# A change to a kernel

A Trainium2 kernel in raw Bass. Each change is traced through the code before it is run; then its result is given, and at the end why.

## The inputs

The reference program's inputs, by name, type and shape:

~~~text
x: float32 [16, 128, 512]
ctx_2048: float32 [16, 128, 512]
mask_BxS2_ik0: int32 [16, 128]
mask_Bx1xSxS2_ff0: float32 [16, 1, 128, 128]
L0_xattn_Wg: float32 [64, 128]
L0_xattn_bg: float32 [64]
L0_xattn_Wtheta: float32 [64, 128]
L0_xattn_btheta: float32 [64]
L0_xattn_Wphi: float32 [64, 128]
L0_xattn_bphi: float32 [64]
L0_xattn_Wz: float32 [128, 64]
L0_xattn_bz: float32 [128]
L0_xattn_gamma: float32 [128]
L0_xattn_beta: float32 [128]
L1_xattn_q_w: float32 [512, 512]
L1_xattn_q_b: float32 [512]
L1_xattn_kv_w: float32 [512, 1024]
L1_xattn_kv_b: float32 [1024]
L1_xattn_out_w: float32 [512, 512]
L1_xattn_out_b: float32 [512]
L1_xattn_postnorm_w: float32 [512]
L1_xattn_mlp_w1: float32 [512, 2048]
L1_xattn_mlp_b1: float32 [2048]
L1_xattn_mlp_w2: float32 [2048, 512]
L1_xattn_mlp_b2: float32 [512]
L2_xattn_ln1_w: float32 [512]
L2_xattn_ln1_b: float32 [512]
L2_xattn_ln2_w: float32 [512]
L2_xattn_ln2_b: float32 [512]
L2_xattn_maa_x: float32 [512]
L2_xattn_maa_w1: float32 [512, 160]
L2_xattn_maa_w2: float32 [5, 32, 512]
L2_xattn_maa_stack: float32 [1, 5, 512]
L2_xattn_time_decay: float32 [512]
L2_xattn_td_w1: float32 [512, 64]
L2_xattn_td_w2: float32 [64, 512]
L2_xattn_u: float32 [32, 16, 1]
L2_xattn_Wr: float32 [512, 512]
L2_xattn_Wk: float32 [512, 512]
L2_xattn_Wv: float32 [512, 512]
L2_xattn_Wg: float32 [512, 512]
L2_xattn_Wo: float32 [512, 512]
L2_xattn_gn_w: float32 [512]
L2_xattn_gn_b: float32 [512]
L2_xattn_ffn_maa_k: float32 [512]
L2_xattn_ffn_maa_r: float32 [512]
L2_xattn_Wfk: float32 [512, 512]
L2_xattn_Wfr: float32 [512, 512]
L2_xattn_Wfv: float32 [512, 512]
L3_xattn_Wq: float32 [512, 512]
L3_xattn_bq: float32 [512]
L3_xattn_Wk: float32 [512, 128]
L3_xattn_bk: float32 [128]
L3_xattn_Wv: float32 [512, 128]
L3_xattn_bv: float32 [128]
L3_xattn_Wo: float32 [512, 512]
L3_xattn_bo: float32 [512]
L3_xattn_gamma: float32 [512]
L3_xattn_beta: float32 [512]
~~~

## The kernel

This version passes the check below. Parts that the changes do not touch are left out, as marked.

~~~python
from contextlib import ExitStack
import concourse.bass as bass
from concourse import mybir
F32 = mybir.dt.float32
F32R = mybir.dt.float32r
I32 = mybir.dt.int32
ALU = mybir.AluOpType
ACT = mybir.ActivationFunctionType
AX = mybir.AxisListType
B = 16
P = 128
D = 512
NC = D // P
# ... lines 14 to 16 left out
H2, D2 = 32, 16
# ... lines 18 to 32 left out
        self.ready, self.free, self.banks, self.per_batch = ready, free, banks, per_batch
# ... lines 34 to 43 left out
        self.bank = self.banks[self.n % len(self.banks)]
# ... lines 45 to 64 left out
        self.ready, self.free, self.bank, self.front, self.loop = ready, free, bank, front, loop
# ... lines 66 to 71 left out
        self.ready, self.free, self.bank = lane.ready, lane.free, lane.bank
        self.claim, self.made, self.read = before + 1, before + 1, before + 2
def layer0(nc, a, PS, sem, C, cols, rows, rows1, ident, hsum, halfs, s_const, s_ident, bn, load_x1, load_ctx1, l0_out,
           weights1, s_w1, ctxT, s_ctx):
    stats, mv, bnt, s_bnv = bn
    with ExitStack() as ctx:
# ... lines 78 to 105 left out
        S = {k: (sem(f"l0_{k}_psum_ready"), sem(f"l0_{k}_psum_free")) for k in rings}
        def ring(k):
            return Ring(*S[k], *rings[k])
        with nc.Block() as block:
            @block.sync
            def _(sp):
# ... lines 112 to 115 left out
                for n in range(2):
                    sp.dma_start(w0[:, n * P:(n + 1) * P].rearrange("p (two o) -> p two o", two=2),
                                 a["w0"][:, n, :].unsqueeze(1).to_broadcast([P, 2, CI])).then_inc(s_w0, 16)
# ... lines 119 to 123 left out
                sp.dma_start(rows[:, :, :], a["rows"].unsqueeze(0).to_broadcast([P, len(ROWS) - ROWS1, D])).then_inc(s_hsum, 16)
                sp.dma_start(rows1[:, :, :], a["rows1"].unsqueeze(0).to_broadcast([P, ROWS1, D])).then_inc(s_hsum, 16)
# ... lines 126 to 392 left out
def layer1(nc, a, PS, sem, C, R, cols_of, ident, halfs, bn_scale, bn_shift, bn, inputs, load_x, load_ctx, loaded, l1_out,
# ... lines 394 to 409 left out
    with ExitStack() as ctx:
# ... lines 411 to 473 left out
        S = {k: (sem(f"l1_{k}_psum_ready"), sem(f"l1_{k}_psum_free")) for k in rings}
# ... lines 475 to 489 left out
        with nc.Block() as block:
# ... lines 491 to 619 left out
            def _(pe):
# ... lines 621 to 625 left out
                def claim(u):
                    pe.wait_ge(u.free, u.claim)
                    return PS[u.bank]
# ... lines 629 to 827 left out
            def _(act):
# ... lines 829 to 839 left out
                def made(u):
                    act.wait_ge(u.ready, u.made)
                    return PS[u.bank]
# ... lines 843 to 852 left out
                def copy_q(i):
                    u = slot(i, "q")
                    ps = made(u)
                    for c in range(NC):
                        ac = nc.scalar.activation(qT[:, c, :], ps[:, c * P:(c + 1) * P], ACT.Identity, bias=C("q_b", c))
                    ac.then_inc(u.free, 1)
                def copy_k(i, half):
                    u = slot(i, f"k{half}")
                    ps = made(u)
                    for e in range(2):
                        c = 2 * half + e
                        ac = nc.scalar.activation(kT[:, c, :], ps[:, e * 256:(e + 1) * 256], ACT.Identity, bias=C("k_b", c))
                    ac.then_inc(u.free, 1)
# ... lines 866 to 869 left out
                def gelu(i, j):
                    u = slot(i + 1, f"h{j}")
                    ps = made(u)
                    for f in range(4):
                        ac = nc.scalar.activation(gT[:, 4 * j + f, :], ps[:, f * P:(f + 1) * P], ACT.Gelu_apprx_tanh,
                                                  bias=C("b1", 4 * j + f))
                    ac.then_inc(u.free, 1)
                def exps(i, g):
                    act.wait_ge(SR.free, SR.read(i, g + 1))
                    for h in pair(g):
                        ac = nc.scalar.activation(probs[:, h, :], probs[:, h, :], ACT.Exp, bias=nmax[:, h:h + 1],
                                                  scale=-1.0, accum_out=rsum[:, h:h + 1])
                    ac.then_inc(s_exp, 1)
# ... lines 883 to 925 left out
                def first_copy(k):
                    act.wait_ge(s_turn0, k + 1)
                    for e in range(2):
                        h = HH + 2 * k + e
                        ac = nc.scalar.activation(probsT[:, :, :, h, :], PS[k][:, 2 * e * P:(2 * e + 2) * P]
                                                  .rearrange("p (n a i) -> p n a i", n=NK, i=D1), ACT.Copy)
                    ac.then_inc(s_copy0, 1)
# ... lines 933 to 952 left out
                for c in range(NC):
                    ac = nc.scalar.activation(xaT2[:, c, 1:P + 1], PS[0][:, c * P:(c + 1) * P], ACT.Identity,
                                              bias=C("ln1_b", c), scale=C("ln1_w", c))
                ac.then_inc(s_xa2, 1)
# ... lines 957 to 959 left out
            def _(dve):
                SR, O = (ring(k) for k in "so")
                dve.wait_ge(s_ones, 1)
                def batch_norm_factors():
# ... lines 964 to 967 left out
                    nc.vector.tensor_scalar(bn_scale[:, :], bnt[:, 1:2], C("bn_gamma"), None, ALU.mult).then_inc(s_bnv, 1)
# ... lines 969 to 986 left out
                def normalise(i, half):
# ... lines 988 to 991 left out
                    for k in range(HH * half, HH * half + HH, 2):
                        nc.vector.tensor_tensor(probs[:, k:k + 2, :], probs[:, k:k + 2, :],
                                                rinv[:, k:k + 2].unsqueeze(2).to_broadcast([P, 2, NK * P]), ALU.mult).then_inc(s_norm, 1)
# ... lines 995 to 1004 left out
                def attention(i):
# ... lines 1006 to 1008 left out
                    nc.vector.tensor_tensor(attnT[:, :, :], PS[b][:, :].rearrange("p (c t) -> p c t", c=NC),
                                            cols_of("v_b").unsqueeze(2).to_broadcast([P, NC, P]), ALU.add).then_inc(O.free, 1)
# ... lines 1011 to 1017 left out
                def rms_norm(i):
                    dve.wait_ge(s_ss, i + 1)
                    nc.vector.tensor_scalar(ms[:, :], ss[:, :], 1.0 / D, 1e-6, ALU.mult, ALU.add).then_inc(s_ms, 1)
                    dve.wait_ge(s_rstd, i + 1)
                    nc.vector.tensor_scalar(an[:, :], ao[:, :], rstd[:, :], None, ALU.mult).then_inc(s_an, 1)
# ... lines 1023 to 1027 left out
                def copy_normed(i):
# ... lines 1029 to 1038 left out
                    nc.vector.tensor_tensor(dst, src, w, ALU.mult).then_inc(s_nT, 1)
                def output(i):
                    u = slot(i + 1, "out")
                    dve.wait_ge(u.ready, u.made)
# ... lines 1043 to 1045 left out
                def first_norm():
# ... lines 1047 to 1053 left out
                    nc.vector.tensor_scalar(nx2[:, :], x2[:, :], mv2[:, 0:1], rstd2[:, :], ALU.subtract, ALU.mult).then_inc(s_nx1, 1)
                def first_shift():
# ... lines 1056 to 1070 left out
                    nc.vector.tensor_scalar(wvm, wvm, 1.0 / D2, None, ALU.mult).then_inc(s_wvm, 1)
# ... lines 1072 to 1127 left out
        self.ready, self.free = bank.ready, bank.free
        self.before = bank.base_free + bank.n_free
        bank.n_free += releases
        bank.n_ready += 1
        self.made = bank.base_ready + bank.n_ready
        self.done = bank.base_free + bank.n_free
        self.bank, self.at, self.psum = bank, bank.n_free, bank.psum
# ... lines 1135 to 1137 left out
        if u.bank not in last or u.at > last[u.bank].at:
# ... lines 1139 to 1142 left out
        self.psum, self.ready, self.free = psum, ready, free
# ... lines 1144 to 1152 left out
def layers23(nc, a, PS, quad, sem, C, R, CS, col_at, ident, hsum, halfs, l1_out, early, s_early, shared, s_w2,
# ... lines 1154 to 1165 left out
    with ExitStack() as ctx:
        def sb(name, shape, dt=F32):
            return ctx.enter_context(nc.sbuf_tensor(name, shape, dt))
        def flat(t):
            return t[:, :, :].rearrange("p c t -> p (c t)")
        def chunked(t):
            return t.rearrange("p (c t) -> p c t", c=NC)
        maa_w1, maa_w2, maa_w2b, td_w1, td_w2 = early
        mlp_w2, gT, latb2, xo = mlp
        W = {"Wg": sb("Wg", [P, NC, D])}
# ... lines 1176 to 1180 left out
        W |= {n: sb(n, [P, NC, D]) for n in ("Wo", "Wfk", "Wfr", "Wfv", "Wq3")}
# ... lines 1182 to 1208 left out
        dev = sb("gn_dev", [P, NC, P])
        sq = sb("gn_squares", [P, NC, P])
        gve = sb("gn_var_eps", [P, H2])
        grs = sb("gn_rstd", [P, H2])
        grr, gated, kk, nx2 = sq, sq, sq, flat(dev)
# ... lines 1214 to 1271 left out
        s_grs = sem("w_gn_rstd_ready")
        s_grr = sem("w_gn_rstd_repeated")
        s_gnorm = sem("w_gn_normed")
        s_gated = sem("w_gated_ready")
# ... lines 1276 to 1289 left out
        s_rinv = sem("a_rinv_ready")
        s_rrep = sem("a_rinv_repeated")
        s_attn = sem("a_attention_ready")
        s_attnT = sem("a_attention_bias_added")
        s_var3 = sem("b_ln_var_ready")
# ... lines 1295 to 1301 stand in the diff
        USES = {("n_xa",): (5, 1), ("p_t5",): (5, 1), ("p_t5t",): (6, 1), ("p_mix",): ("quad", RG), ("p_mix4",): ("quad", 1),
                ("p_u1",): (5, 1), ("p_w",): (7, 1), ("p_k",): (7, 1), ("p_r",): (6, 1), ("p_v",): (6, 1), ("p_g",): (7, 1),
                ("p_level", 0): ("quad", 1), ("p_level", 1): ("quad", 1), ("p_level", 2): ("quad", 1), ("p_level", 3): ("quad", 1),
                ("p_level", 4): ("quad", 1), ("p_level", 5): ("quad", 1), ("p_level", 6): ("quad", 1), ("p_s0",): (7, 1),
                ("w_var",): (7, 1), ("w_rstd",): (6, 1), ("w_out",): (5, 1), ("w_xc",): (5, 1), ("w_fk",): (5, 1), ("w_fr",): (5,
                1), ("w_fv",): (7, 1), ("a_x",): (6, 1), ("a_q",): (5, 1), ("a_kv",): (5, 1), ("a_score", 0): ("quad", RG),
                ("a_score", 1): ("quad", RG), ("a_norm",): (6, 1), ("b_out",): (7, 1)}
        ORDER = dict(
            pe=[("a_x",), ("p_t5",), ("w_var",), ("p_t5t",), ("a_kv",), ("p_mix",), ("b_out",), ("a_q",), ("w_rstd",), ("p_mix4",),
                ("p_k",), ("a_score", 0), ("p_u1",), ("p_r",), ("a_score", 1), ("p_w",), ("w_out",), ("p_level", 0), ("p_v",),
# ... lines 1312 to 1314 left out
            act=[("a_x",), ("p_t5",), ("p_t5t",), ("a_kv",), ("p_xm", 0), ("p_xm", 1), ("p_xm", 2), ("p_xm", 3), ("a_q",),
                 ("b_store",), ("p_xm", 4), ("w_rstd",), ("p_k",), ("a_exp", 1), ("p_u1",), ("a_exp", 2), ("p_r",), ("p_w",),
                 ("a_exp", 0), ("a_exp", 3), ("a_exp", 5), ("a_exp", 4), ("w_xc",), ("p_v",), ("a_exp", 7), ("p_g",), ("a_exp", 6),
                 ("w_fk",), ("w_fr",), ("a_norm",), ("n_xa",), ("p_level6",), ("a_bias",), ("p_wkv",)],
            dve=[("w_var",), ("p_s0c",), ("n_ln1",), ("p_xm", 0), ("b_out",), ("p_xm", 3), ("b_ln",), ("p_xm", 1), ("w_rstd",),
                 ("p_xm", 2), ("a_max", 3), ("a_max", 1), ("a_max", 2), ("a_max", 0), ("p_xm", 4), ("w_gate",), ("a_max", 5),
                 ("a_max", 7), ("a_max", 6), ("a_max", 4), ("p_rup", 0), ("w_out",), ("a_turn", 0), ("p_merge", 0), ("a_turn", 1),
# ... lines 1322 to 1330 left out
        HEAD = dict(
            pe=[(0, "p_t5"), (0, "p_t5t"), (0, "p_mix"), (15, "m_out", 1), (0, "p_r"), (0, "p_u1"), (0, "p_mix4"), (0, "p_k"), (0,
# ... lines 1333 to 1335 left out
                "p_mix4"), (1, "p_r"), (1, "p_w"), (2, "n_xa"), (0, "w_rstd"), (1, "p_level", 0), (1, "p_v"), (1, "p_level", 1), (0,
                "w_out"), (1, "p_level", 2), (1, "p_g"), (1, "p_level", 3), (0, "w_xc"), (2, "p_t5"), (1, "p_level", 4), (0,
                "a_kv"), (2, "p_t5t"), (1, "p_level", 5), (0, "w_fk"), (1, "p_level", 6), (0, "w_fr"), (2, "p_mix"), (0, "w_fv"),
                (1, "p_s0"), (1, "p_av"), (0, "a_x"), (2, "p_mix4"), (1, "p_av6"), (0, "a_q"), (1, "w_var"), (2, "p_u1"), (0,
                "a_score", 0), (2, "p_r"), (2, "p_w"), (1, "w_rstd"), (0, "a_score", 1), (2, "p_k"), (1, "w_out"), (3, "n_xa"), (2,
# ... lines 1341 to 1437 left out
        TAIL_BANK = {(13, ("a_x",)): 6, (15, ("p_t5",)): 5, (14, ("w_var",)): 7, (15, ("p_t5t",)): 5, (13, ("a_kv",)): 6, (12,
                     ("b_out",)): 7, (13, ("a_q",)): 5, (14, ("w_rstd",)): 6, (15, ("p_k",)): 7, (15, ("p_u1",)): 7, (15, ("p_r",)):
                     5, (15, ("p_w",)): 6, (14, ("w_out",)): 6, (15, ("p_v",)): 5, (14, ("w_xc",)): 7, (15, ("p_g",)): 6, (14,
                     ("w_fk",)): 7, (14, ("w_fr",)): 7, (14, ("w_fv",)): 7, (13, ("a_norm",)): 6, (15, ("p_s0",)): 7, (14,
                     ("a_x",)): 7, (15, ("w_var",)): 5, (14, ("a_kv",)): 5, (13, ("b_out",)): 7, (14, ("a_q",)): 6, (15,
                     ("w_rstd",)): 7, (15, ("w_out",)): 6, (15, ("w_xc",)): 6, (15, ("w_fk",)): 5, (15, ("w_fr",)): 6, (15,
# ... lines 1444 to 1450 left out
        def steps(eng, name_of, segments):
# ... lines 1452 to 1454 left out
            def step(*index):
                index = dict(zip(stages, index))
                uses = {}
                for key in ORDER["pe"]:
                    if key in USES and index[key[0][0]] is not None:
                        bank, releases = USES[key]
                        uses[key] = Use(banks[bank], releases)
# ... lines 1462 to 1465 left out
            for b, *key in HEAD["pe"]:
                key = tuple(key)
                if key in USES:
                    bank, releases = USES[key]
                    early[b + stages.index(key[0][0])][key] = Use(banks[HEAD_BANK.get((b, key), bank)], releases)
# ... lines 1471 to 1480 left out
            step(*(B - 1 - k for k in range(last + 1)))
            late = {i: {} for i in range(B, B + last)}
            for b, *key in TAIL["pe"]:
                key = tuple(key)
# ... lines 1485 to 1490 stand in the diff
                segments[name](b, late[b + stages.index(name[0])], *args)
        def products(lv):
            if lv == 0:
                return flat(w0)
# ... lines 1495 to 1501 left out
        def last_probs(k):
            t = AD[:, 8 * (k % RG):8 * (k % RG) + 8, :].rearrange("p n t -> p (n t)") if k < RG else flat(xmix[:, k - RG, :, :])
# ... lines 1504 to 1508 left out
        with nc.Block() as block:
            @block.sync
            def _(sp):
# ... lines 1512 to 1530 left out
                def w_lda(i, uses):
                    if later(i):
                        u = uses[("a_score", 1)]
                        sp.wait_ge(u.free, u.done)
                    sp.dma_start(ctxT[:, :, :], a["ctxT"][i]).then_inc(s_inA, 16)
                    sp.dma_start(mask[:, :], a["mask3"][i]).then_inc(s_inA, 16)
                def p_v(i, uses):
# ... lines 1538 to 1543 left out
                    sp.wait_ge(u.free, u.done)
# ... lines 1545 to 1566 left out
                def x_wld(i, uses):
                    sp.wait_ge(s_stored1, 16 * (B + 1))
                    for h in range(HC):
                        sp.dma_start(W["Wo"][D2 * h:D2 * (h + 1), :, :], a["Wo"][h:P:HC, :, :]).then_inc(s_w3, 16)
                    for n in ("Wfk", "Wfr", "Wfv"):
                        sp.dma_start(W[n][:, :, :], a[n]).then_inc(s_w3, 16)
# ... lines 1573 to 1575 left out
                    sp.dma_start(W["Wo3"][:, :, :], a["Wo3"]).then_inc(s_w4, 16)
# ... lines 1577 to 1579 left out
            def _(pool):
# ... lines 1581 to 1583 left out
                def x_wg(i, uses):
                    for c in range(NC):
                        nc.gpsimd.tensor_copy(W["Wg"][:, c, :].rearrange("p (m h j) -> p m h j", m=NC, j=D2),
                                              wgraw[:, c, :].rearrange("p (m j h) -> p m h j", m=NC, j=D2)).then_inc(s_wg, 1)
                def power(dst, src, n=1):
                    return nc.gpsimd.tensor_tensor(dst, src, halfs[:, 0:n], ALU.pow)
# ... lines 1590 to 1595 left out
                def n_rstd(i, uses):
                    pool.wait_ge(s_var1, i + 1)
                    power(rstd[:, :], ve[:, :]).then_inc(s_rstd1, 1)
# ... lines 1599 to 1602 left out
                def p_s0b(i, uses):
# ... lines 1604 to 1606 left out
                    nc.gpsimd.tensor_tensor(s0b[:, :, :, :], s0[:, :, :].unsqueeze(2).to_broadcast([P, NC, HC, D2]),
                                            hsum[:, :].unsqueeze(1).unsqueeze(3).to_broadcast([P, NC, HC, D2]), ALU.mult)\
                        .then_inc(s_s0b, 1)
                def p_wl(i, uses):
# ... lines 1611 to 1613 left out
                    src, at, n = flat(w0), 0, D
                    for lv in range(1, LV):
# ... lines 1616 to 1620 left out
                        nc.gpsimd.tensor_tensor(dst, pairs[:, :, 0], pairs[:, :, 1], ALU.mult).then_inc(s_wl, 1)
                        src, at = dst, at + n
                def p_ur(i, uses):
                    u = uses[("p_r",)]
                    pool.wait_ge(u.free, u.done)
# ... lines 1626 to 1628 left out
                    nc.gpsimd.tensor_tensor(rm[:, :, :].rearrange("p c (n two) -> p c n two", two=2),
                                            rT[:, :, :].rearrange("p c (n two) -> p c n two", two=2),
                                            ue[:, :, :].unsqueeze(2).to_broadcast([P, NC, HALF, 2]), ALU.mult).then_inc(s_ur, 1)
                def p_k0(i, uses):
                    u = uses[("p_k",)]
                    pool.wait_ge(u.free, u.done)
                    odd = [t[:, :, :, :].rearrange("p c (n two) e -> p c n (two e)", two=2)[:, :, :, 2:4] for t in (K0, K2)]
                    nc.gpsimd.tensor_tensor(odd[0], odd[1], CS("u").unsqueeze(2).unsqueeze(3).to_broadcast([P, NC, HALF, 2]), ALU.mult)\
                        .then_inc(s_k0, 1)
                def p_kup(i, uses, lv):
                    if lv:
                        u = uses[("p_level", lv)]
                        pool.wait_ge(u.ready, u.made)
                    else:
                        u = uses[("p_k",)]
                        pool.wait_ge(u.free, u.done)
                        pool.wait_ge(s_wl, (LV - 1) * (i + 1))
                    n = 1 << lv
                    k, ks = [t[:, :, :, :].rearrange("p c t e -> p (c t e)").rearrange("p (n two w) -> p n two w", two=2, w=2 * n)[:, :, 0, :]
                             for t in (K2, K0 if lv == 0 else K2)]
                    w = products(lv).rearrange("p (n two) -> p n two", two=2)[:, :, 1]
                    nc.gpsimd.tensor_tensor(k, ks, w.unsqueeze(2).to_broadcast([P, D // (2 * n), 2 * n]), ALU.mult)\
                        .then_inc(s_kup, 1)
# ... lines 1652 to 1663 stand in the diff
                        pool.wait_ge(s_sx2, i)
                    pool.sem_inc(s_hold, 1)
                    nc.gpsimd.tensor_copy(xcT[:, :, 0], row0[:, :]).then_inc(s_first2, 1)
                def w_rstd2(i, uses):
                    pool.wait_ge(s_var2, i + 1)
                    power(rstdb[:, :], veb[:, :]).then_inc(s_rstd2, 1)
# ... lines 1670 to 1674 left out
                def a_norm(i, uses):
# ... lines 1676 to 1681 left out
                    nc.gpsimd.tensor_copy(rrep.rearrange("p (c g d) -> p c g d", c=G3, d=D3),
                                          rinv[:, :, :].rearrange("p g c -> p c g").unsqueeze(3)
                                          .to_broadcast([P, G3, KV3, D3])).then_inc(s_rrep, 1)
                def b_rstd(i, uses):
                    pool.wait_ge(s_var3, i + 1)
                    power(lrstd[:, :], lve[:, :]).then_inc(s_rstd3, 1)
                steps(pool, "pool", dict(x_zero=x_zero, x_wg=x_wg, n_first=n_first, n_rstd=n_rstd, p_xm=p_xm, p_s0b=p_s0b, p_wl=p_wl, p_ur=p_ur, p_k0=p_k0, p_kup=p_kup,
                                         w_pow=w_pow, w_rep=w_rep, w_first=w_first, w_rstd2=w_rstd2, a_x3b=a_x3b, a_norm=a_norm,
                                         b_rstd=b_rstd))
            @block.tensor
            def _(pe):
                def m_out(i, uses, j):
# ... lines 1694 to 1700 stand in the diff
                def turn4(u, b, src):
                    claim(u)
                    for c in range(NC):
                        mm = nc.tensor.transpose(PS[b][:, c * P:(c + 1) * P], src[:, c * P:(c + 1) * P], ident[:, :])
                    mm.then_inc(u.ready, 1)
                def channel_major(u, b, w, xT):
                    claim(u)
# ... lines 1708 to 1711 left out
                def token_major(u, b, w, xT):
                    claim(u)
# ... lines 1714 to 1722 left out
                def n_xa(i, uses):
                    pe.wait_ge(s_nx1, i + 1)
                    turn4(uses[("n_xa",)], uses[("n_xa",)].psum, nx)
                def p_t5(i, uses):
                    u, b = uses[("p_t5",)], uses[("p_t5",)].psum
                    if isinstance(i, int) and i == 0:
                        pe.wait_ge(s_early, 16 * 8)
                    claim(u)
# ... lines 1731 to 1734 left out
                def p_t5t(i, uses):
                    u, b = uses[("p_t5t",)], uses[("p_t5t",)].psum
                    claim(u)
# ... lines 1738 to 1741 left out
                def p_mix(i, uses):
                    u, t = uses[("p_mix",)], uses[("p_t5t",)]
                    claim(u)
                    pe.wait_ge(t.free, t.done)
# ... lines 1746 to 1751 left out
                def p_mix4(i, uses):
                    u, t = uses[("p_mix4",)], uses[("p_t5t",)]
                    claim(u)
                    pe.wait_ge(t.free, t.done)
# ... lines 1756 to 1766 left out
                def p_w(i, uses):
                    u, b, t = uses[("p_w",)], uses[("p_w",)].psum, uses[("p_u1",)]
                    claim(u)
                    pe.wait_ge(t.free, t.done)
# ... lines 1771 to 1793 left out
                def p_level(i, uses, lv):
# ... lines 1795 to 1803 left out
                    for c in range(NC):
# ... lines 1805 to 1821 left out
                        if lv == 6:
                            for r in range(RG):
                                rr = slice(SB * r, SB * r + SB)
# ... lines 1825 to 1829 left out
                def p_s0(i, uses):
                    u, b = uses[("p_s0",)], uses[("p_s0",)].psum
                    claim(u)
# ... lines 1833 to 1837 left out
                def p_av(i, uses):
                    b, t = uses[("p_s0",)].psum, uses[("p_level", 5)]
                    pe.wait_ge(s_v2, 64 * i + 64)
                    pe.wait_ge(t.free, t.done)
# ... lines 1842 to 1848 left out
                def p_av6(i, uses):
                    u, b, t = uses[("p_s0",)], uses[("p_s0",)].psum, uses[("p_level", 6)]
                    pe.wait_ge(t.free, t.done)
# ... lines 1852 to 1856 left out
                def w_var(i, uses):
                    u, b = uses[("w_var",)], uses[("w_var",)].psum
                    claim(u)
                    pe.wait_ge(s_sq, i + 1)
                    for c in range(NC):
                        mm = nc.tensor.matmul(PS[b][:, HC * c:HC * (c + 1)], sq[:, c, :], hsum[:, :], start=True, stop=True)
                    mm.then_inc(u.ready, 1)
                def w_rstd(i, uses):
                    u, b = uses[("w_rstd",)], uses[("w_rstd",)].psum
# ... lines 1866 to 1877 stand in the diff
                    turn4(uses[("w_xc",)], uses[("w_xc",)].psum, nx2)
                def w_fk(i, uses):
                    pe.wait_ge(s_xk2, i + 1)
                    channel_major(uses[("w_fk",)], uses[("w_fk",)].psum, columns(W["Wfk"]), rows(xk2))
                def w_fr(i, uses):
                    pe.wait_ge(s_xr2, i + 1)
                    token_major(uses[("w_fr",)], uses[("w_fr",)].psum, W["Wfr"], rows(xr2))
                def w_fv(i, uses):
                    pe.wait_ge(s_kk, i + 1)
                    token_major(uses[("w_fv",)], uses[("w_fv",)].psum, W["Wfv"], rows(kk))
                def a_x(i, uses):
                    pe.wait_ge(s_x3, i + 1)
                    turn4(uses[("a_x",)], uses[("a_x",)].psum, x3)
                def a_q(i, uses):
# ... lines 1892 to 1894 left out
                    pe.wait_ge(t.free, t.done)
                    channel_major(uses[("a_q",)], uses[("a_q",)].psum, columns(W["Wq3"]), rows(x3T))
                def a_kv(i, uses):
                    u, b = uses[("a_kv",)], uses[("a_kv",)].psum
                    if isinstance(i, int) and i == 0:
                        pe.wait_ge(s_w4, 16 * 4)
                    claim(u)
# ... lines 1902 to 1907 left out
                def a_score(i, uses, half):
                    u = uses[("a_score", half)]
                    claim(u)
                    if half == 0:
                        for t in latest([uses[("a_q",)], uses[("a_kv",)]]):
                            pe.wait_ge(t.free, t.done)
                    for c in range(2):
                        for r in range(RG):
                            rr = slice(SB * r, SB * r + SB)
# ... lines 1917 to 1926 left out
                def a_value(i, uses, half):
# ... lines 1928 to 1933 left out
                    else:
                        for t in latest([uses[("a_turn", RG * half + r)] for r in range(RG)]):
                            pe.wait_ge(t.free, t.done)
# ... lines 1937 to 1947 left out
                steps(pe, "pe", dict(m_out=m_out, n_xa=n_xa, p_t5=p_t5, p_t5t=p_t5t, p_mix=p_mix, p_mix4=p_mix4, p_u1=p_u1, p_w=p_w, p_k=p_k, p_r=p_r, p_v=p_v,
                                     p_g=p_g, p_level=p_level, p_s0=p_s0, p_av=p_av, p_av6=p_av6, w_var=w_var,
                                     w_rstd=w_rstd, w_out=w_out, w_xc=w_xc, w_fk=w_fk, w_fr=w_fr, w_fv=w_fv, a_x=a_x, a_q=a_q,
                                     a_kv=a_kv, a_score=a_score, a_turn=a_turn, a_value=a_value, a_norm=a_norm, b_out=b_out))
            @block.scalar
            def _(act):
# ... lines 1954 to 1956 left out
                def made(u, b):
                    act.wait_ge(u.ready, u.made)
                    return PS[b]
# ... lines 1960 to 1962 left out
                def scaled(dst, ps, w, b, u):
                    for c in range(NC):
                        ac = nc.scalar.activation(dst[:, c, 1:P + 1], ps[:, c * P:(c + 1) * P], ACT.Identity,
                                                  bias=C(b, c), scale=C(w, c))
                    ac.then_inc(u.free, 1)
# ... lines 1968 to 1972 left out
                def p_t5(i, uses):
                    u, ps = use(uses, "p_t5")
                    nc.scalar.activation(t5[:, 0:P], ps[:, 0:P], ACT.Tanh)
                    nc.scalar.activation(t5[:, P:2 * P].rearrange("p (m d) -> p m d", m=NC),
                                         ps[:, P:P + DM].unsqueeze(1).to_broadcast([P, NC, DM]), ACT.Tanh).then_inc(u.free, 1)
                    act.wait_ge(u.free, u.done)
# ... lines 1979 to 1982 left out
                def p_xm(i, uses, f):
                    u = uses[("p_mix",)] if f < NM - 1 else uses[("p_mix4",)]
                    act.wait_ge(u.ready, u.made)
                    for c in range(NC):
                        ps = PS[f][:, c * P:(c + 1) * P] if f < NM - 1 else PS[c][:, 0:P]
                        ac = nc.scalar.activation(xmix[:, f, c, :], ps, ACT.Identity, bias=C("maa_stack", f * NC + c))
                    ac.then_inc(u.free, 1)
# ... lines 1990 to 1994 left out
                def p_w(i, uses):
                    u, ps = use(uses, "p_w")
                    for c in range(NC):
                        ac = nc.scalar.activation(w0[:, c, :], ps[:, c * P:(c + 1) * P], ACT.Exp, bias=C("decay", c))
                    ac.then_inc(u.free, 1)
                    act.wait_ge(u.free, u.done)
                    nc.scalar.activation(w0[:, :, :], w0[:, :, :], ACT.Exp, scale=-1.0).then_inc(s_w, 1)
                def p_k(i, uses):
# ... lines 2003 to 2005 left out
                    for e in range(2):
                        for odd, dst in enumerate((K0, K2)):
                            ac = nc.scalar.activation(dst[:, :, :, e].rearrange("p c (n two) -> p c n two", two=2)[:, :, :, odd],
                                                      ps[:, :].rearrange("p (c n two) -> p c n two", c=NC, two=2)[:, :, :, odd],
                                                      ACT.Copy, scale=emask[:, e:e + 1])
                    ac.then_inc(u.free, 1)
                def p_r(i, uses):
                    u, ps = use(uses, "p_r")
                    nc.scalar.activation(rT[:, :, :], chunked(ps[:, :]), ACT.Copy).then_inc(u.free, 1)
                def p_v(i, uses):
                    u, ps = use(uses, "p_v")
                    nc.scalar.activation(v[:, :, :, :], ps[:, :].rearrange("p (c j h) -> p c h j", c=NC, j=D2), ACT.Copy)\
                        .then_inc(u.free, 1)
                def p_g(i, uses):
                    u, ps = use(uses, "p_g")
                    if later(i):
                        act.wait_ge(s_gated, i)
                    nc.scalar.activation(g[:, :, :], chunked(ps[:, :]), ACT.Tanh, scale=0.5).then_inc(s_tanh, 1)
                def p_level6(i, uses):
                    u = uses[("p_level", 6)]
                    act.wait_ge(u.ready, u.made)
                    nc.scalar.activation(AD6[:, :, :].rearrange("p (r n) t -> p r (n t)", r=RG), quad[:, 0:RG, 0:256],
                                         ACT.Copy).then_inc(u.free, 1)
                def p_wkv(i, uses):
                    u = uses[("p_s0",)]
                    act.wait_ge(u.ready, u.made)
                    if later(i):
                        t = uses[("w_fv",)]
                        act.wait_ge(t.ready, t.made)
                    ps = chunked(PS[uses[("p_s0",)].psum][:, :])
                    nc.scalar.activation(sq[:, :, :], ps, ACT.Square).then_inc(s_sq, 1)
                    nc.scalar.activation(dev[:, :, :], ps, ACT.Copy).then_inc(u.free, 1)
                    act.wait_ge(u.free, u.done)
# ... lines 2039 to 2048 stand in the diff
                def w_xc(i, uses):
                    u, ps = use(uses, "w_xc")
                    scaled(xcT, ps, "ln2_w", "ln2_b", u)
                def w_fk(i, uses):
                    u, ps = use(uses, "w_fk")
                    nc.scalar.activation(kk[:, :, :], chunked(ps[:, :]), ACT.Relu).then_inc(u.free, 1)
                    act.wait_ge(u.free, u.done)
# ... lines 2056 to 2060 left out
                def a_x(i, uses):
                    u, ps = use(uses, "a_x")
                    nc.scalar.activation(x3T[:, :, :], chunked(ps[:, :]), ACT.Copy).then_inc(u.free, 1)
                def a_q(i, uses):
                    u, ps = use(uses, "a_q")
                    for c in range(G3):
                        ac = nc.scalar.activation(qT[:, c, :], ps[:, c * P:(c + 1) * P], ACT.Identity, bias=bq[:, c:c + 1],
                                                  scale=D3 ** -0.5)
                    ac.then_inc(u.free, 1)
# ... lines 2070 to 2079 left out
                def a_exp(i, uses, k):
# ... lines 2081 to 2083 left out
                    for c in range(2):
                        for e in range(2):
# ... lines 2086 to 2088 left out
                            ac = nc.scalar.activation(s, s, ACT.Exp, bias=nmax[:, k, 2 * c + e:2 * c + e + 1], scale=-1.0,
                                                      accum_out=rsum[:, kv, gr:gr + 1])
                    ac.then_inc(s_exp, 1)
                def a_norm(i, uses):
                    u, ps = use(uses, "a_norm")
                    nc.scalar.activation(attn, chunked(ps[:, :]), ACT.Copy).then_inc(u.free, 1)
                def a_bias(i, uses):
                    if later(i):
                        u = uses[("b_out",)]
                        act.wait_ge(u.ready, u.made)
# ... lines 2099 to 2103 left out
                steps(act, "act", dict(m_store=m_store, n_xa=n_xa, p_t5=p_t5, p_t5t=p_t5t, p_xm=p_xm, p_u1=p_u1, p_w=p_w, p_k=p_k, p_r=p_r, p_v=p_v, p_g=p_g,
                                       p_level6=p_level6, p_wkv=p_wkv, w_rstd=w_rstd, w_xc=w_xc, w_fk=w_fk, w_fr=w_fr,
# ... lines 2106 to 2109 left out
            def _(dve):
                E = dict(n=Steps(3), w=Steps(2), b=Steps(3))
                dve.sem_inc(s_store, 16)
                n_setup = 0
                def made_constant(op):
                    nonlocal n_setup
# ... lines 2116 to 2122 stand in the diff
                    made_constant(nc.vector.tensor_scalar(bq[:, :], CS("bq3"), D3 ** -0.5, None, ALU.mult))
                    made_constant(nc.vector.tensor_reduce(emask[:, :], hsum[:, :].rearrange("p (h e) -> p e h", e=2), AX.X, ALU.add))
                    made_constant(nc.vector.tensor_reduce(eye[:, :], ident[:, :].rearrange("p (t e) -> p t e", e=2), AX.X, ALU.add))
                    dve.wait_ge(s_setup, n_setup)
                    made_constant(nc.vector.tensor_scalar(bk3e[:, :], emask[:, :], C("bk3"), None, ALU.mult))
# ... lines 2128 to 2144 left out
                def made(u):
                    dve.wait_ge(u.ready, u.made)
                def use(uses, name):
                    u = uses[(name,)]
                    made(u)
                    return u, PS[u.psum]
# ... lines 2151 to 2161 left out
                def n_nx(i, uses):
                    dve.wait_ge(s_rstd1, i + 1)
                    nc.vector.tensor_scalar(nx[:, :], x[:, :], mv[:, 0:1], rstd[:, :], ALU.subtract, ALU.mult)\
                        .then_inc(s_nx1, 1)
                def n_shift(i, uses):
                    u = uses[("n_xa",)]
                    dve.wait_ge(u.free, u.done)
# ... lines 2169 to 2179 left out
                def p_xm(i, uses, f):
# ... lines 2181 to 2183 left out
                    else:
                        u = uses[("p_mix4",)]
                        dve.wait_ge(u.free, u.done)
                    nc.vector.tensor_tensor(xmix[:, f, :, :], xmix[:, f, :, :], sx[:, :, :], ALU.mult).then_inc(s_mixed, 1)
                def p_gate(i, uses):
                    u, ps = use(uses, "p_g")
                    dve.wait_ge(s_tanh, i + 1)
                    nc.vector.scalar_tensor_tensor(out=flat(g), in0=flat(g), scalar=1.0, in1=ps[:, :],
                                                   op0=ALU.add, op1=ALU.mult).then_inc(u.free, 1)
                grid = quad[:, 0:RG, :].rearrange("p r (n t) -> p (r n) t", t=HALF)
                def p_rup(i, uses, lv):
                    if lv:
                        made(uses[("p_level", lv)])
# ... lines 2197 to 2203 left out
                    odd = flat(rT).rearrange("p (n two w) -> p n two w", two=2, w=n)[:, :, 1, :]
                    nc.vector.tensor_tensor(odd, odd, w.unsqueeze(2).to_broadcast([P, D // (2 * n), n]), ALU.mult).then_inc(s_rup, 1)
                def p_merge(i, uses, lv):
                    u = uses[("p_level", lv)]
                    made(u)
                    if lv:
                        t = uses[("p_level", lv - 1)]
                        dve.wait_ge(t.free, t.done)
# ... lines 2212 to 2217 left out
                    if lv == 0:
                        op = nc.vector.copy_predicated(AD[:, :, :], lm[:, NLM:NLM + HALF].unsqueeze(1).to_broadcast([P, RG * NC * 2, HALF]),
                                                       grid)
                    elif lv < 5:
                        op = nc.vector.copy_predicated(
                            AD[:, :, :].rearrange("p q (n two w) -> p q n two w", two=2, w=n)[:, :, :, 1, :],
                            lm[:, at:at + m].unsqueeze(1).unsqueeze(3).to_broadcast([P, RG * NC * 2, m, n]),
# ... lines 2225 to 2228 left out
                def p_s0c(i, uses):
                    dve.wait_ge(s_s0, 16 * i + 16)
                    nc.vector.tensor_reduce(s0m[:, :], s0[:, :, :], AX.X, ALU.add).then_inc(s_s0m, 1)
                    dve.wait_ge(s_s0m, i + 1)
                    nc.vector.scalar_tensor_tensor(out=s0[:, :, :], in0=s0m[:, :].unsqueeze(2).to_broadcast([P, NC, D2]),
                                                   scalar=-1.0 / D2, in1=s0[:, :, :], op0=ALU.mult, op1=ALU.add).then_inc(s_s0c, 1)
                def w_var(i, uses):
# ... lines 2236 to 2241 stand in the diff
                    if i == B - 1:
# ... lines 2243 to 2248 stand in the diff
                    E["w"].begin(i)
                    u, ps = use(uses, "w_out")
                    dve.wait_ge(s_xres, 32 * i + 32)
                    nc.vector.tensor_tensor(x1[:, :], ps[:, :], xres[:, :], ALU.add).then_inc(u.free, 1)
                    dve.wait_ge(u.free, u.done)
                    layer_norm_stats(x1[:, :], st6b, mvb, veb, 1e-5, E["w"], s_dveW, s_var2)
                    E["w"].end()
                def w_ln2(i, uses):
                    dve.wait_ge(s_rstd2, i + 1)
                    nc.vector.tensor_scalar(nx2, x1[:, :], mvb[:, 0:1], rstdb[:, :], ALU.subtract, ALU.mult)\
                        .then_inc(s_nx2, 1)
                def w_sx(i, uses):
                    u = uses[("w_xc",)]
                    dve.wait_ge(u.free, u.done)
                    dve.wait_ge(s_first2, i + 1)
                    nc.vector.tensor_tensor(sx2[:, :, :], xcT[:, :, 0:P], xcT[:, :, 1:P + 1], ALU.subtract).then_inc(s_sx2, 1)
                def ffn_in(dst, name):
                    for c in range(NC):
                        op = nc.vector.scalar_tensor_tensor(out=dst[:, c, :], in0=sx2[:, c, :], scalar=C(name, c),
                                                            in1=xcT[:, c, 1:P + 1], op0=ALU.mult, op1=ALU.add)
                    return op
                def w_xk(i, uses):
                    dve.wait_ge(s_sx2, i + 1)
                    if later(i):
                        u = uses[("a_q",)]
                        dve.wait_ge(u.ready, u.made)
                    ffn_in(xk2, "ffn_k").then_inc(s_xk2, 1)
                def w_xr(i, uses):
                    dve.wait_ge(s_sx2, i + 1)
                    if later(i):
                        u = uses[("a_score", 1)]
                        dve.wait_ge(u.ready, u.made)
                    ffn_in(xr2, "ffn_r").then_inc(s_xr2, 1)
                def w_fv(i, uses):
                    u, ps = use(uses, "w_fv")
                    t = uses[("w_fr",)]
                    dve.wait_ge(t.free, t.done)
                    nc.vector.scalar_tensor_tensor(out=sig, in0=sig, scalar=1.0, in1=ps[:, :],
                                                   op0=ALU.add, op1=ALU.mult).then_inc(u.free, 1)
                    dve.wait_ge(u.free, u.done)
                    if later(i):
                        dve.wait_ge(s_x3b, i)
                    nc.vector.scalar_tensor_tensor(out=x3[:, :], in0=sig, scalar=0.5, in1=x1[:, :],
                                                   op0=ALU.mult, op1=ALU.add).then_inc(s_x3, 1)
# ... lines 2293 to 2320 left out
                def a_copy(i, uses, k):
# ... lines 2322 to 2325 left out
                    nc.vector.tensor_copy(last_probsT(k), PS[u.psum][:, :]).then_inc(u.free, 1)
# ... lines 2327 to 2329 left out
                def a_norm(i, uses):
                    u = uses[("a_norm",)]
                    dve.wait_ge(s_av, 2 * (i + 1))
                    dve.wait_ge(u.free, u.done)
                    if i == B - 1:
                        nc.vector.tensor_tensor(attn, chunked(PS[OAV][:, :]), attn, ALU.mult).then_inc(s_attn, 1)
# ... lines 2336 to 2341 left out
                def b_out(i, uses):
# ... lines 2343 to 2346 left out
                    dve.wait_ge(u.free, u.done)
                    layer_norm_stats(y, lst6, lmv, lve, 1e-6, E["b"], s_dveA, s_var3)
                def b_ln(i, uses):
                    dve.wait_ge(s_rstd3, i + 1)
                    dve.wait_ge(s_store, 16 * i + 16)
                    nc.vector.scalar_tensor_tensor(out=out[:, :], in0=y, scalar=lmv[:, 0:1], in1=R("gamma3"),
                                                   op0=ALU.subtract, op1=ALU.mult).then_inc(s_dveA, E["b"].tick())
                    dve.wait_ge(s_dveA, E["b"].now)
                    nc.vector.scalar_tensor_tensor(out=out[:, :], in0=out[:, :], scalar=lrstd[:, :], in1=R("beta3"),
                                                   op0=ALU.mult, op1=ALU.add).then_inc(s_out, 1)
# ... lines 2357 to 2361 left out
def program(nc, a):
    ctx = ExitStack()
    with ctx:
        def sb(name, shape, dt=F32):
            return ctx.enter_context(nc.sbuf_tensor(name, shape, dt))
        def sem(name):
            return ctx.enter_context(nc.semaphore(name))
        quad = ctx.enter_context(nc.psum_tensor("quad", [P, 4, 512], F32))
        PS = [quad[:, k, :] for k in range(4)]
# ... lines 2371 to 2450 left out
        def load_ctx1(sp, i):
            sp.dma_start(maski[:, :], a["mask1"][i].unsqueeze(0).to_broadcast([P, P])).then_inc(s_mask, 16)
# ... lines 2453 to 2542 left out
~~~

## The check

Each version is built for the chip and then run in the instruction-level simulator with its race detector on. The run must end, and the outputs must be finite and agree with the reference within bounds. A version can fail by a data race, a semaphore race, a deadlock, NaN or inf, wrong values, a read of memory that it has not written, or a refusal by the build. The simulator fills memory that was never written with NaN and refuses most reads of bytes that still belong to an earlier tile.

## Change 1, to the kernel above

~~~diff
--- before.py
+++ after.py
@@ -1295,7 +1295,7 @@
         s_rstd3 = sem("b_ln_rstd_ready")
         s_out = sem("b_out_ready")
         s_store = sem("out_stored")
-        s_mlp = sem("l1_last_output_ready")
+        s_last = sem("l1_last_output_then_half_of_last_rstd_ready")
         s_mlpx = sem("l1_last_output_added")
         OAV = 4
         S = {k: (sem(f"l23_{k}_psum_ready"), sem(f"l23_{k}_psum_free")) for k in ("quad", 5, 6, 7)}
@@ -1485,6 +1485,8 @@
                 i = b + stages.index(key[0][0])
                 if key in USES or key[0] == "a_turn":
                     bank, releases = USES.get(key, (0, 1))
+                    if (b, *key) == (B - 1, "w_rstd"):
+                        releases = 2
                     late[i][key] = Use(banks[TAIL_BANK.get((b, key), bank)], releases)
             late[B + 1]["p_g",] = late[B]["p_g",]
             for b, name, *args in TAIL[name_of]:
@@ -1652,12 +1654,24 @@
                 def w_pow(i, uses):
                     u = uses[("w_var",)]
                     pool.wait_ge(u.free, u.done)
+                    if i == B - 1:
+                        power(grs[:, 0:H2 // 2], gve[:, 0:H2 // 2], H2 // 2).then_inc(s_grs, 1)
+                        pool.wait_ge(s_grs, B)
+                        repeat_rstd(0, H2 // 2)
+                        power(grs[:, H2 // 2:H2], gve[:, H2 // 2:H2], H2 // 2).then_inc(s_grs, 1)
+                        return
                     power(grs[:, :], gve[:, :], H2).then_inc(s_grs, 1)
+                def repeat_rstd(h0, h1):
+                    nc.gpsimd.tensor_copy(flat(grr)[:, D2 * h0:D2 * h1].rearrange("p (h j) -> p h j", j=D2),
+                                          grs[:, h0:h1].unsqueeze(2).to_broadcast([P, h1 - h0, D2])).then_inc(s_grr, 1)
                 def w_rep(i, uses):
+                    if i == B - 1:
+                        pool.wait_ge(s_grs, B + 1)
+                        repeat_rstd(H2 // 2, H2)
+                        return
                     pool.wait_ge(s_grs, i + 1)
                     pool.sem_inc(s_hold, 1)
-                    nc.gpsimd.tensor_copy(flat(grr).rearrange("p (h j) -> p h j", j=D2), grs[:, :].unsqueeze(2).to_broadcast([P, H2, D2]))\
-                        .then_inc(s_grr, 1)
+                    repeat_rstd(0, H2)
                 def w_first(i, uses):
                     pool.wait_ge(s_xres, 32 * i + 32)
                     if later(i):
@@ -1694,7 +1708,7 @@
                     for f in range(4 * j, 4 * j + 4):
                         mm = nc.tensor.matmul(PS[OAV][:, :], gT[:, f, :], mlp_w2[:, f, :], start=False, stop=(f == 15))
                     if j == 3:
-                        mm.then_inc(s_mlp, 1)
+                        mm.then_inc(s_last, 1)
                 def claim(u):
                     if not isinstance(u.before, int) or u.before > 0:
                         pe.wait_ge(u.free, u.before)
@@ -1866,12 +1880,25 @@
                     claim(u)
                     pe.wait_ge(s_grr, i + 1)
                     for c in range(NC):
+                        if i == B - 1 and c == NC // 2:
+                            mm.then_inc(s_last, 1)
+                            pe.wait_ge(s_grr, B + 1)
+                            pe.wait_ge(u.free, u.done - 1)
                         mm = nc.tensor.transpose(PS[b][:, c * P:(c + 1) * P], flat(grr)[:, c * P:(c + 1) * P], ident[:, :])
                     mm.then_inc(u.ready, 1)
                 def w_out(i, uses):
                     if isinstance(i, int) and i == 0:
                         pe.wait_ge(s_w3, 16 * (HC + 3))
                     pe.wait_ge(s_gated, i + 1)
+                    if i == B - 1:
+                        u = uses[("w_out",)]
+                        claim(u)
+                        for c in range(NC):
+                            if c == NC // 2:
+                                pe.wait_ge(s_gated, B + 1)
+                            mm = nc.tensor.matmul(PS[u.psum][:, :], gated[:, c, :], W["Wo"][:, c, :], start=(c == 0), stop=(c == NC - 1))
+                        mm.then_inc(u.ready, 1)
+                        return
                     token_major(uses[("w_out",)], uses[("w_out",)].psum, W["Wo"], rows(gated))
                 def w_xc(i, uses):
                     pe.wait_ge(s_nx2, i + 1)
@@ -2039,10 +2066,16 @@
                     act.sem_inc(s_ogc, 1)
                 def w_rstd(i, uses):
                     u = uses[("w_rstd",)]
-                    act.wait_ge(u.free, u.done)
+                    if i == B - 1:
+                        act.wait_ge(u.free, u.done - 1)
+                    else:
+                        act.wait_ge(u.free, u.done)
                     if isinstance(i, int) and i == 0:
                         act.wait_ge(s_gn, 16 * 2 * HC)
                     for c in range(NC):
+                        if i == B - 1 and c == NC // 2:
+                            ac.then_inc(s_gnorm, 1)
+                            act.wait_ge(u.free, u.done)
                         ac = nc.scalar.activation(dev[:, c, :], dev[:, c, :], ACT.Identity, bias=gn[:, NC + c:NC + c + 1],
                                                   scale=gn[:, c:c + 1])
                     ac.then_inc(s_gnorm, 1)
@@ -2116,7 +2149,7 @@
                     n_setup += 1
                     op.then_inc(s_setup, 1)
                 def m_add(i, uses):
-                    dve.wait_ge(s_mlp, 1)
+                    dve.wait_ge(s_last, 1)
                     dve.wait_ge(s_stored1, 16 * i + 16)
                     nc.vector.tensor_tensor(xo[:, :], PS[OAV][:, :], latb2[:, :], ALU.add).then_inc(s_mlpx, 1)
                 def x_setup(i, uses):
@@ -2236,6 +2269,14 @@
                     u, ps = use(uses, "w_var")
                     nc.vector.tensor_scalar(gve[:, :], ps[:, 0:H2], 1.0 / D2, 1e-5, ALU.mult, ALU.add).then_inc(u.free, 1)
                 def w_rstd(i, uses):
+                    if i == B - 1:
+                        u, h = uses[("w_rstd",)], NC // 2
+                        ps = chunked(PS[u.psum][:, :])
+                        dve.wait_ge(s_last, 2)
+                        nc.vector.tensor_tensor(dev[:, 0:h, :], dev[:, 0:h, :], ps[:, 0:h, :], ALU.mult).then_inc(u.free, 1)
+                        made(u)
+                        nc.vector.tensor_tensor(dev[:, h:, :], dev[:, h:, :], ps[:, h:, :], ALU.mult).then_inc(u.free, 1)
+                        return
                     u, ps = use(uses, "w_rstd")
                     nc.vector.tensor_tensor(dev[:, :, :], dev[:, :, :], chunked(ps[:, :]), ALU.mult).then_inc(u.free, 1)
                 def w_gate(i, uses):
@@ -2243,6 +2284,14 @@
                         u = uses[("p_g",)]
                         dve.wait_ge(u.free, u.done)
                     dve.wait_ge(s_gnorm, i + 1)
+                    if i == B - 1:
+                        for k in range(2):
+                            c = slice(NC // 2 * k, NC // 2 * k + NC // 2)
+                            if k:
+                                dve.wait_ge(s_gnorm, B + 1)
+                            nc.vector.scalar_tensor_tensor(out=gated[:, c, :], in0=dev[:, c, :], scalar=0.5, in1=g[:, c, :],
+                                                           op0=ALU.mult, op1=ALU.mult).then_inc(s_gated, 1)
+                        return
                     nc.vector.scalar_tensor_tensor(out=gated[:, :, :], in0=dev[:, :, :], scalar=0.5, in1=g[:, :, :],
                                                    op0=ALU.mult, op1=ALU.mult).then_inc(s_gated, 1)
                 def w_out(i, uses):
~~~

### Trace

**Step 1. Hunks in order.**
- Semaphore `s_mlp` becomes `s_last`.
- `steps`: `Use` of `(15, "w_rstd")` gets `releases = 2`, on bank 7 by `TAIL_BANK`.
- Pool `w_pow`, `repeat_rstd` and `w_rep`: at i=15 the power and the repeat are halved. They touch `grs`, `gve`, `grr`, `s_grs`, `s_grr`, and one `s_hold` increment is gone.
- PE `m_out`: the increment goes to `s_last`.
- PE `w_rstd`: two transposes, increment `s_last`, two waits, two transposes. PE `w_out`: its own four-matmul loop, bank 6, with a wait in the middle.
- ACT `w_rstd`: halves of `dev`, two increments of `s_gnorm`.
- DVE `m_add`: wait renamed. DVE `w_rstd`: two halves, two releases. DVE `w_gate`: two halves, two increments of `s_gated`.

**Step 2. Does the second release reach every engine's count?**
The edit stands in `for b, *key in TAIL["pe"]`, inside `steps`, which each engine calls. With key `("w_rstd",)`, `(b, *key)` is `(15, "w_rstd")`, so the comparison holds once. `Use` does `bank.n_free += releases`, then `self.done = bank.base_free + bank.n_free`. If F is the count before, then before=F, done-1=F+1 and done=F+2. Later users of bank 7, such as `(15, ...)` entries, get before≥F+2. DVE increments `u.free` exactly twice, once per half. The counts agree. The printed entry `(15, ("w_rstd",)): 7` is in the tail table, so index 15 of this stage does not come from `step`.

**Step 3. Is `i == B - 1` safe for the looped trips?**
DVE `a_norm` already branches on the same comparison with the same kind of index. For trips 0, 7 and 14 the old path is taken. `repeat_rstd(0, H2)` gives columns 0:512 and a broadcast of [P, 32, 16], identical to the removed copy.

**Step 4. Pool at i=15.**
Before it, `s_grs`=15 and `s_grr`=15. `w_pow` waits for the release of `w_var`, which follows DVE's write of `gve` and hence PE's read of all of `sq`. The first power writes `grs[:, 0:16]`, making `s_grs` 16. The Trainium skill's GPSIMD page warns that consecutive Pool instructions are no barrier between cores; here `pool.wait_ge(s_grs, B)` waits for 16 before the copy reads `grs`. The second power is issued after that wait, so only the first can make 16. The copy writes `flat(grr)[:, 0:256]` and makes `s_grr` 16. The second power writes `grs[:, 16:32]`, disjoint from what the copy reads, and makes 17. `w_rep` waits for 17 and writes 256:512, making `s_grr` 17. `halfs[:, 0:16]` is a prefix of the 32 columns already used.
`grr` is `sq`, also `kk` and `gated`. Could `w_fv(14)` still be reading `kk` when the first half is now written earlier? ACT `p_wkv(15)` waited `t.ready, t.made` of `w_fv` before it wrote `sq`; `s_sq`, `w_var` and its release follow. That is ordered without the old place of `w_rep`.
`repeat_rstd` is defined after `w_pow` but before `steps` calls either, so the name resolves.

**Step 5. The dropped `s_hold`.**
Two printed Pool places increment it. No printed line waits for it. Whether an omitted line does is not shown; the verdict does not rest on it.

**Step 6. PE `w_rstd`, i=15.**
`claim(u)` waits F, `s_grr`≥16, then c=0 and c=1 read `grr` columns 0:256, written in Step 4. At c=2, `mm` is the c=1 transpose and gets `s_last`. The queue then waits `s_grr`≥17 and `u.free`≥F+1, and writes columns 256:512 of bank 7. DVE's first half waits `s_last`≥2, reads columns 0:256, and increments free to F+1. PE is held until that read completes, so PE-write and DVE-read never share the bank; disjoint columns would not have sufficed, per the PSUM page of the Trainium skill. DVE's second half waits `made(u)`, after PE's last transpose. The bank is safe in both directions.

**Step 7. Can different increments meet the `s_last` waits?**
`m_out` j=3 increments first, in the head (`(15, "m_out", 1)` with `HEAD`), and `w_rstd(15)` second, in the tail. Both are attached to PE matmuls, which the TensorE page says complete in program order. Value 1 means the MLP output; value 2 means both. `m_add` at 1 cannot be satisfied by the later one alone, and DVE at 2 cannot pass on the early one.

**Step 8. Is `dev` complete before DVE's earlier first half?**
`p_wkv` writes `dev` and releases the `p_s0` bank, 7 in the tail. `w_rstd(15)` is bank 7 too, so `claim(u)` covers that release, and it precedes the transposes that raise `s_last`. DVE inherits the order.

**Step 9. ACT and the gate.**
ACT waits F+1, handles `dev` chunks 0 and 1, and its c=1 activation takes `s_gnorm` from 15 to 16. It waits F+2 for chunks 2 and 3, then 17. DVE's second half touches only `dev[:, 2:, :]` meanwhile. `w_gate` waits 16, writes `gated[:, 0:2]`, then 17 and `gated[:, 2:4]`. `gated` overlays `grr`: the transposes of both halves are done, since DVE already passed `made(u)`; Pool's second copy precedes them through `s_grr` 17. Both scalar_tensor_tensor operands stay in SBUF from partition 0, shapes [P, 2, P] equal. ACT's `p_g` wait of at most 15 on `s_gated` is untouched.

**Step 10. PE `w_out`.**
`s_gated` 16 means the first half. After the claim, c=0 (start) and c=1 read chunks 0 and 1; the wait for 17 precedes c=2 and c=3 (stop). One group, bank 6, all 512 columns, a single release by DVE as before. The body of `token_major` is left out, but tokens come from `gated[:, c, :]` as lhsT against `Wo[:, c, :]`, which contracts channels chunk by chunk and is the needed product. The weight wait is for i=0, long passed.

**Step 11. Does the new PE-on-DVE wait close a cycle?**
The local chain is Pool first half, PE, DVE first half, PE, DVE second half, with ACT following. It has no loop. A cycle needs a DVE operation ahead of its `w_rstd(15)` that depends on a PE operation behind PE's. Most of the `TAIL` lists are left out. In `ORDER`, DVE has `b_out` before `w_rstd` and `a_max` after; PE has `b_out` before `w_rstd` and `a_score` after, which is compatible. Nothing printed shows a cycle.

**Step 12. Half boundaries.**
Heads 0..15 times 16 columns are 0:256, which are chunks 0 and 1; NC // 2 = 2. All splits match, so values are unchanged.

**Step 13. Weighing.**
No fault stands in the printed lines. The riskiest new access is PE's second pair of transposes into bank 7 while DVE reads its first half; `pe.wait_ge(u.free, u.done - 1)` closes it. The remaining doubt is a deadlock through the unseen tail order, or an unseen `s_hold` waiter. The forecast is that the version passes.

Verdict before the run: it passes the check (chance of passing: 84 in 100).

### Result

The version passed the check.

## Why change 1 passed

A near version failed with a data race:

~~~text
PsumBankConflict: PSUM bank conflict (core 0): DVE READ(bank7) and the earlier PE WRITE(bank7) both use PSUM bank 7, partitions 0-31, and nothing orders them: the earlier instruction is PE instruction #11004 and engine DVE is only synchronized with PE instructions through #11002.
Prior Instruction I-14021 :  PE Matmult out=[dt.float32@bank7_set+384:[[512, 128], [1, 128]]] in=[dt.float32@ident_set:[[128, 128], [1, 128]], dt.float32@gn_squares_set+384:[[512, 128], [1, 128]]] start_tensor_calc=True stop_tensor_calc=True is_transpose=True tile_size=(128, 128) tile_position=(0, 0)  update:S[l23_7_psum_ready]++1
[cut]
~~~

From that version to this one:

~~~diff
--- before.py
+++ after.py
@@ -1884,4 +1884,5 @@
                             mm.then_inc(s_last, 1)
                             pe.wait_ge(s_grr, B + 1)
+                            pe.wait_ge(u.free, u.done - 1)
                         mm = nc.tensor.transpose(PS[b][:, c * P:(c + 1) * P], flat(grr)[:, c * P:(c + 1) * P], ident[:, :])
                     mm.then_inc(u.ready, 1)
~~~

The easiest place to break is bank 7 at i = 15. DVE's first half reads columns 0:256 after `dve.wait_ge(s_last, 2)`, while PE still has two transposes to write at columns 256:512. The halves share no column but share a bank, and the Trainium skill's PSUM page says that different addresses in one bank and quadrant still collide.

`pe.wait_ge(u.free, u.done - 1)` keeps this right. With count F before the use, `releases = 2` makes `u.done` F+2. PE therefore waits for F+1, which only DVE's first read brings. `made(u)` holds DVE's second read until PE's last transpose.

The near version lacks just that line. Its message names PE #11004, with output at `bank7_set+384`, the c = 3 transpose, and says DVE is synchronized with PE only through #11002. By the numbering, #11002 is likely the c = 1 transpose, which carries `mm.then_inc(s_last, 1)`. The DVE read is likely the first half, since the second waits `made(u)`. The wait on `s_grr` orders PE after Pool, not after DVE.

That two engines in one bank and quadrant must be ordered is stated by both the message and the skill page. Whether this version is clean on a chip is not run.

The trace in hindsight. The forecast was right. Step 6 decided it: it named the DVE read of columns 0:256 against PE's writes to 256:512 and closed it with the F+1 wait, and the near run confirms that reason. Step 2 supplied the count, F+1 and F+2.

Step 7 rests on a guess: the printed head entry is `(15, "m_out", 1)`, while the j = 3 entry that increments `s_last` is in left-out lines. Step 11 leans on left-out `TAIL` lists, and step 5 on unseen waiters of `s_hold`. Step 10 infers the body of `token_major`.

The pass settles these doubts for the simulator: no deadlock, no race on `s_last`, no starved `s_hold` waiter and no wrong values.

To carry over. When a PSUM tile's production is split so that another engine reads the first half early, check that the producer waits for that read before it writes the rest in the same bank and quadrant, even at disjoint columns. Check also that the release count grew to give that wait its own value.
